# A change to a kernel

A Trainium2 kernel in raw Bass for eight cores. Each change is traced through the code before it is run; then its result is given, and at the end why.

## The inputs

From the reference program:

~~~python
kernel_name = 'mk_seq_postln_d1_jaxref_4096_8fc910'
def setup_inputs(seed: int = 0):
    np.random.seed(seed)
    _w = jnp.asarray
    def _L0_attn_setup():
        import jax, jax.numpy as jnp
        import numpy as np
        import math
        D_MODEL = 2048
        D_STATE = 16
        EXPAND = 2
        D_INNER = D_MODEL * EXPAND
        DT_RANK = math.ceil(D_MODEL / 16)
        BATCH, SEQ_LEN = (2, 512)
        key = jax.random.key(seed)
        ks = jax.random.split(key, 6)
        x = jax.random.normal(ks[0], (BATCH, SEQ_LEN, D_INNER), dtype=jnp.float32)
        A_log = jnp.log(jax.random.uniform(ks[1], (D_INNER, D_STATE), minval=0.5, maxval=16.0, dtype=jnp.float32))
        D = jnp.ones((D_INNER,), dtype=jnp.float32)
        x_proj_w = 0.02 * jax.random.normal(ks[2], (DT_RANK + 2 * D_STATE, D_INNER), dtype=jnp.float32)
        dt_init_std = DT_RANK ** (-0.5)
        dt_proj_w = jax.random.uniform(ks[3], (D_INNER, DT_RANK), minval=-dt_init_std, maxval=dt_init_std, dtype=jnp.float32)
        dt = jnp.exp(jax.random.uniform(ks[4], (D_INNER,), dtype=jnp.float32) * (math.log(0.1) - math.log(0.001)) + math.log(0.001))
        dt = jnp.clip(dt, 0.0001, None)
        dt_proj_b = dt + jnp.log(-jnp.expm1(-dt))
        return {'x': x, 'A_log': A_log, 'D': D, 'x_proj_w': x_proj_w, 'dt_proj_w': dt_proj_w, 'dt_proj_b': dt_proj_b}
    _L0_attn_in = _L0_attn_setup()
    def _L0_ffn_setup():
        import jax, jax.numpy as jnp
        import numpy as np
        QMAX = 127.0
        key = jax.random.key(seed)
        k1, k2 = jax.random.split(key)
        input_act = jax.random.normal(k1, (4, 2048, 4096), dtype=jnp.float32)
        weight = jax.random.normal(k2, (4096, 4096), dtype=jnp.float32) * 0.02
        return {'input_act': input_act, 'weight': weight}
    _L0_ffn_in = _L0_ffn_setup()
    _d = {
        "L0_attn_x": _L0_attn_in["x"],
        "L0_attn_A_log": _L0_attn_in["A_log"],
        "L0_attn_D": _L0_attn_in["D"],
        "L0_attn_x_proj_w": _L0_attn_in["x_proj_w"],
        "L0_attn_dt_proj_w": _L0_attn_in["dt_proj_w"],
        "L0_attn_dt_proj_b": _L0_attn_in["dt_proj_b"],
        "L0_ffn_weight": _L0_ffn_in["weight"],
    }
    _x0 = _d["L0_attn_x"]
    _d["L0_attn_x"] = jax.random.normal(jax.random.fold_in(jax.random.key(seed), 1), (4, 2048, 4096), dtype=_x0.dtype)
    del _x0
    return _d
~~~

## The kernel

This version passes the check below. Parts that the changes do not touch are left out, as marked.

~~~python
from contextlib import ExitStack
import numpy as np
import concourse.bass as bass
import concourse.mybir as mybir
from concourse.bass_utils import run_bass_kernel_spmd
F32 = mybir.dt.float32
BF16 = mybir.dt.bfloat16
F16 = mybir.dt.float16
AF = mybir.ActivationFunctionType
OP = mybir.AluOpType
AX = mybir.AxisListType
MAGIC = 1536.0
EPS = 1e-5
def _build(D, P, L, N, R):
    assert D == 4096 and P == 1024 and L == 1024 and N == 16 and R == 128
    T = P + L
    NT = D // 128
    G = NT * N
    NC8 = L // 128
    XP = R + 2 * N
    NB = D // 128
    NJ = D // 512
    nc = bass.Bass("TRN2", target_bir_lowering=False)
    def dram_in(name, shape, dt=F32):
        return nc.dram_tensor(name, shape, dt, kind="ExternalInput").ap()
    xT = dram_in("xT", [D, T])
    x_own = dram_in("x_own", [L, D])
    alog_in = dram_in("alog", [128, NT * N])
    dvec_in = dram_in("dvec", [128, NT])
    dtb_in = dram_in("dtb", [128, NT])
    xpw_in = dram_in("xpw", [128, NT * XP])
    dtw_in = dram_in("dtw", [R, D])
# ... lines 33 to 44 stand in the diff
            return es.enter_context(nc.semaphore(name))
        l_small, l_xw, l_dw = sem("l_small"), sem("l_xw"), sem("l_dw")
        l_x = [sem(f"l_x{k}") for k in range(4)]
        l_cst, l_C = sem("l_cst"), sem("l_C")
        l_xt = [sem(f"l_xt{k}") for k in range(2)]
        l_yst = [sem(f"l_yst{k}") for k in range(2)]
        l_xe = [sem(f"l_xe{k}") for k in range(2)]
# ... lines 52 to 66 stand in the diff
        v_z, v_nm, v_am, v_qs = sem("v_z"), sem("v_nm"), sem("v_am"), sem("v_qs")
        v_wam, v_wqs, v_ev = sem("v_wam"), sem("v_wqs"), sem("v_ev")
        v_tiny = sem("v_tiny")
        v_asc, v_fo, v_r = sem("v_asc"), sem("v_fo"), sem("v_r")
        v_var, v_n = sem("v_var"), sem("v_n")
        a_A, a_xc, a_dtin = sem("a_A"), sem("a_xc"), sem("a_dtin")
# ... lines 73 to 78 stand in the diff
        def sb(stack, name, cols, dt=F32, parts=128):
            return stack.enter_context(nc.sbuf_tensor(name, [parts, cols], dt))
        def pst(stack, name, cols, dt=F32):
# ... lines 82 to 87 stand in the diff
        damax = sb(es, "damax", NC8)
        dqs = sb(es, "dqs", NC8)
        dssq = sb(es, "dssq", NC8)
        dlnv = sb(es, "dlnv", NC8)
        drstd = sb(es, "drstd", NC8)
        asc = sb(es, "asc", NC8)
        wamax = sb(es, "wamax", NB)
        wrec = sb(es, "wrec", NB)
        wqs = sb(es, "wqs", NB)
        wsc = sb(es, "wsc", NB)
        rsum = sb(es, "rsum", NC8 * NJ)
        rssq = sb(es, "rssq", NC8 * NJ)
        fst = sb(es, "fst", NC8 * 8)
        esAD = ExitStack()
        dtin = sb(esAD, "dtin", T, BF16)
        dtw16 = sb(esAD, "dtw16", D, BF16)
# ... lines 104 to 110 left out
        dwf = sb(esX, "dwf", D)
        xld = [sb(esX, f"xld{k}", T) for k in range(4)]
        xb = [sb(esX, f"xb{k}", T, BF16) for k in range(4)]
        ps_dtin = pst(esX, "ps_dtin", T)
        ps_bc = pst(esX, "ps_bc", T)
# ... lines 116 to 121 left out
        Crep = sb(esD, "Crep", N * L, BF16)
# ... lines 123 to 129 left out
        x16 = [sb(esD, f"x16{k}", L, BF16) for k in range(2)]
        dD = [sb(esD, f"dD{k}", 128, BF16) for k in range(2)]
        Er = [sb(esD, f"Er{k}", P, BF16) for k in range(3)]
        dAr = [sb(esD, f"dAr{k}", L, BF16) for k in range(3)]
        hr = [sb(esD, f"hr{k}", L, BF16) for k in range(3)]
        gr = [sb(esD, f"gr{k}", L, BF16) for k in range(3)]
        carry = sb(esD, "carry", 2 * N)
        y16 = sb(esD, "y16", L, BF16)
        yT16 = [sb(esD, f"yT16{k}", L, BF16) for k in range(2)]
        ps_P = pst(esD, "ps_P", P)
        ps_O = pst(esD, "ps_O", L)
        ps_y = pst(esD, "ps_y", L)
        ps_dt = pst(esD, "ps_dt", 512)
        ps_tr = pst(esD, "ps_tr", 1024, BF16)
        esD.close()
        esAD.close()
        esF = ExitStack()
        xqT = sb(esF, "xqT", NT * L, BF16)
        slab = [sb(esF, f"slab{k}", NT * 512, BF16) for k in range(2)]
        Wn = [sb(esF, f"Wn{k}", D) for k in range(2)]
# ... lines 150 to 165 stand in the diff
                tr_at[("y", i - 1)] = len(tr_at)
            if i + 1 < NT:
# ... lines 168 to 177 stand in the diff
            sp.dma_start(out=xwf[:], in_=xpw_in[:]).then_inc(l_xw, 16)
            sp.dma_start(out=alog[:], in_=alog_in[:]).then_inc(l_small, 16)
            sp.dma_start(out=dtb[:], in_=dtb_in[:]).then_inc(l_small, 16)
# ... lines 181 to 186 stand in the diff
                    if i % 2 == 0:
                        sp.wait_ge(v_xc, (i - 4) // 2 + 1)
                    else:
                        sp.wait_ge(a_xc, (i - 4) // 2 + 1)
                sp.dma_start(out=xld[k][:], in_=xT[i * 128 : (i + 1) * 128, :]).then_inc(l_x[k], 16)
# ... lines 192 to 200 left out
            for q in range(4):
                sp.dma_start(
                    out=Crep[:, q * 4 * L : (q + 1) * 4 * L],
                    in_=bass.AP(c_hbm.tensor, q * 4 * L, [[0, 128], [1, 4 * L]]),
                ).then_inc(l_C, 16)
            for i in range(NT):
# ... lines 207 to 210 left out
                if i >= 1:
                    sp.wait_ge(a_tr, tr_at[("y", i - 1)] + 1)
                    sp.dma_start(
                        out=bass.AP(yT_hbm.tensor, (i - 1) * 128, [[D, 128], [128 * D, NC8], [1, 128]]),
# ... lines 215 to 218 left out
            sp.dma_start(
                out=bass.AP(yT_hbm.tensor, i * 128, [[D, 128], [128 * D, NC8], [1, 128]]),
# ... lines 221 to 225 left out
            def load_x(tt):
                if tt >= 2:
                    sp.wait_ge(l_dst[tt % 2], 16 * (tt // 2))
                    sp.wait_ge(a_q, tt - 1)
                sp.dma_start(out=xe[tt % 2], in_=x_own[tt * 128 : (tt + 1) * 128, :]).then_inc(l_xe[tt % 2], 16)
            def load_y(tt):
# ... lines 232 to 323 stand in the diff
        def _(pe):
            pe.wait_ge(v_xw, 1)
            for i in range(NT):
                if i % 2 == 0:
                    pe.wait_ge(v_xc, i // 2 + 1)
# ... lines 329 to 333 left out
                for c in range(T // 512):
                    mm = pe.matmul(ps_bc[0 : 2 * N, c * 512 : (c + 1) * 512],
                                   xw16[:, i * XP + R : (i + 1) * XP],
                                   xb[i % 4][:, c * 512 : (c + 1) * 512], start=(i == 0), stop=(i == NT - 1))
                mm.then_inc(p_xproj, 1)
            pe.wait_ge(v_bc, 1)
            for c in range(2 * NC8):
                mm = pe.matmul(ps_tr[:, c * 32 : (c + 1) * 32], bcS[:, c * 128 : (c + 1) * 128],
                               identb[0:32, 0:32], is_transpose=True, start=True, stop=True)
            mm.then_inc(p_bt, 1)
# ... lines 344 to 352 left out
            def transpose_u(i, half):
# ... lines 354 to 359 left out
                for c in range(NC8):
                    mm = pe.matmul(ps_tr[:, c * 128 : (c + 1) * 128],
                                   ubuf[:, half * P + c * 128 : half * P + (c + 1) * 128], identb[:],
                                   is_transpose=True, start=True, stop=True)
                mm.then_inc(p_tr, 1)
            def transpose_y(i):
                pe.wait_ge(a_tr, tr_at[("y", i)])
                pe.wait_ge(a_y, i + 1)
                for c in range(NC8):
                    mm = pe.matmul(ps_tr[:, c * 128 : (c + 1) * 128], y16[:, c * 128 : (c + 1) * 128],
                                   identb[:], is_transpose=True, start=True, stop=True)
                mm.then_inc(p_tr, 1)
            def dbx_prefix(g):
# ... lines 373 to 379 left out
                for c in range(NC8):
                    o = (n * NC8 + c) * 128
                    mm = pe.matmul(ps_P[:, c * 128 : (c + 1) * 128], uT[i % 2][:, c * 128 : (c + 1) * 128],
                                   diagP[:, o : o + 128], start=True, stop=True)
                mm.then_inc(p_P, 1)
            def dbx_own(g):
# ... lines 386 to 395 left out
                for c in range(NC8):
                    o = (n * NC8 + c) * 128
                    mm = pe.matmul(ps_O[:, c * 128 : (c + 1) * 128],
                                   uT[i % 2][:, P + c * 128 : P + (c + 1) * 128],
                                   diagO[:, o : o + 128], start=True, stop=True)
                mm.then_inc(p_O, 1)
            def sum_states(g):
# ... lines 403 to 412 left out
                for c in range(L // 512):
                    mm = pe.matmul(ps_y[:, c * 512 : (c + 1) * 512], identb[:],
                                   gr[g % 3][:, c * 512 : (c + 1) * 512], start=False, stop=(n == N - 1))
                mm.then_inc(p_ns, 1)
# ... lines 417 to 421 left out
            for g in range(G):
                i, n = divmod(g, N)
# ... lines 424 to 447 left out
            def transpose_q(tt, grp):
                k = kE(tt, grp)
                if grp == 0:
                    pe.wait_ge(a_q, tt + 1)
# ... lines 452 to 458 stand in the diff
                k = kW(b, grp)
                if grp == 0:
                    pe.wait_ge(a_wq, b + 1)
# ... lines 462 to 468 stand in the diff
                q = jg * NC8 + tt
                if jg == 0:
                    n = 16 + (2 * (tt - 3) if tt >= 4 else 0)
                    pe.wait_ge(v_ev, n)
                    pe.wait_ge(a_ev, n)
# ... lines 474 to 510 stand in the diff
                if i >= 4:
                    act.wait_ge(p_xproj, i - 3)
                act.activation(xb[i % 4][:], xld[i % 4][:], AF.Copy).then_inc(a_xc, 1)
            act.wait_ge(p_xproj, NT)
            act.activation(dtin[:, 0:1024], ps_dtin[:, 0:1024], AF.Copy).then_inc(a_dtin, 1)
            def exp_dt(i, c):
# ... lines 517 to 519 left out
                act.activation(ebuf[:, (c % 2) * 512 : (c % 2 + 1) * 512], ps_dt[:], AF.Exp,
                               bias=dtb[:, i : i + 1]).then_inc(a_exp, 1)
            def ln_dt(i, half):
                act.wait_ge(a_exp, 4 * i + 2 * half + 2)
                if half == 0:
                    act.activation(dts[i % 2][:, 0:P], ebuf[:], AF.Ln, bias=1.0,
                                   accum_out=tot[i % 2][:]).then_inc(a_ln, 1)
                else:
                    act.activation(dts[i % 2][:, P:T], ebuf[:], AF.Ln, bias=1.0).then_inc(a_ln, 1)
            def diag_D(i):
                if i >= 2:
                    act.wait_ge(p_ns, N * (i - 2) + 1)
                act.activation(dD[i % 2][:], identb[:], AF.Copy, scale=dvec[:, i : i + 1]).then_inc(a_dd, 1)
            def evac_u(i, half):
# ... lines 534 to 539 left out
                act.activation(uT[i % 2][:, half * P : (half + 1) * P], ps_tr[:], AF.Copy).then_inc(a_tr, 1)
            def evac_y(i):
# ... lines 542 to 544 left out
                act.activation(y16[:], ps_y[:], AF.Copy).then_inc(a_y, 1)
            def evac_yT(i):
# ... lines 547 to 549 left out
                act.activation(yT16[i % 2][:], ps_tr[:], AF.Copy).then_inc(a_tr, 1)
            def decay_prefix(g):
# ... lines 552 to 556 left out
                act.activation(Er[g % 3][:], dts[i % 2][:, 0:P], AF.Exp,
                               scale=A_sb[:, g : g + 1]).then_inc(a_E, 1)
            def decay_own(g):
# ... lines 560 to 564 left out
                act.activation(dAr[g % 3][:], dts[i % 2][:, P:T], AF.Exp,
                               scale=A_sb[:, g : g + 1]).then_inc(a_dA, 1)
# ... lines 567 to 581 left out
            for g in range(G):
                i, n = divmod(g, N)
# ... lines 584 to 601 left out
                        diag_D(i + 1)
                    if n == 13:
                        evac_u(i + 1, 1)
            evac_y(NT - 1)
# ... lines 606 to 614 stand in the diff
                               bias=eps_sb[:]).then_inc(a_rs, 1)
                act.wait_ge(a_rs, 2 * tt + 1)
# ... lines 617 to 628 stand in the diff
                dst = bass.AP(xqT, grp * 8 * L + tt * 128, [[NT * L, 128], [L, 8], [1, 128]])
                act.activation(dst, ps_T[k % 2][:].rearrange("p (a b) -> p a b", b=128), AF.Copy,
                               bias=-MAGIC).then_inc(a_ev, 1)
            def evac_W(b, grp):
                k = kW(b, grp)
                act.wait_ge(p_T, k + 1)
                if b >= 4 and b < 8:
                    act.wait_ge(l_dst[0], 16 * 4)
                    act.wait_ge(l_dst[1], 16 * 4)
# ... lines 638 to 648 stand in the diff
                quant_x(tt)
                quant_W(tt)
                evac_q(tt, 1)
# ... lines 652 to 684 stand in the diff
            def step(ins):
                ins.then_inc(v_tiny, 1)
                tiny[0] += 1
                v.wait_ge(v_tiny, tiny[0])
# ... lines 689 to 706 left out
            for n in range(N):
                for c in range(NC8):
                    o = (n * NC8 + c) * 128
                    ins = v.tensor_scalar_mul(diagP[:, o : o + 128], identb[:], BT[:, c * 32 + n : c * 32 + n + 1])
# ... lines 711 to 717 left out
            def reverse_sum(i):
                v.wait_ge(a_ln, 2 * i + 1)
                v.wait_ge(g_u, 2 * i + 1)
                nc.vector.tensor_tensor_scan(dts[i % 2][:, 0:P], ones[:], dts[i % 2][:, 0:P], tot[i % 2][:],
                                             OP.mult, OP.subtract).then_inc(v_R, 1)
            def last_state(g):
                v.wait_ge(a_E, g + 1)
                v.wait_ge(p_P, g + 1)
                nc.vector.scalar_tensor_tensor(Er[g % 3][:], Er[g % 3][:], 1.0, ps_P[:], OP.mult, OP.mult,
                                               accum_out=carry[:, g % 32 : g % 32 + 1]).then_inc(v_P, 1)
            def scan(g):
# ... lines 729 to 733 left out
                nc.vector.tensor_tensor_scan(hr[g % 3][:], dAr[g % 3][:], ps_O[:], carry[:, g % 32 : g % 32 + 1],
                                             OP.mult, OP.add).then_inc(v_O, 1)
# ... lines 736 to 745 left out
            def add_y(tt):
                v.wait_ge(l_xe[tt % 2], 16 * (tt // 2 + 1))
                v.wait_ge(l_ye, 16 * (tt + 1))
                nc.vector.scalar_tensor_tensor(xe[tt % 2], xe[tt % 2], 1.0, ye[:], OP.mult, OP.add,
                                               accum_out=zsum[:, tt : tt + 1]).then_inc(v_z, 1)
                v.wait_ge(v_z, tt + 1)
                v.tensor_scalar_mul(nmean[:, tt : tt + 1], zsum[:, tt : tt + 1], -1.0 / D).then_inc(v_nm, 1)
            def absmax_d(tt):
# ... lines 754 to 758 left out
                v.tensor_scalar_mul(dqs[:, tt : tt + 1], dqs[:, tt : tt + 1], 127.0).then_inc(v_qs, 1)
            def act_scale(tt):
                v.wait_ge(a_rs, 2 * tt + 2)
                nc.vector.scalar_tensor_tensor(asc[:, tt : tt + 1], damax[:, tt : tt + 1], 1.0 / 127.0,
                                               drstd[:, tt : tt + 1], OP.mult, OP.mult).then_inc(v_asc, 1)
            def absmax_W(b):
                v.wait_ge(l_W[b % 2], 16 * (b // 2 + 1))
                v.reduce_max(wamax[:, b : b + 1], Wn[b % 2][:], axis=AX.X,
                             apply_absolute_value=True).then_inc(v_wam, 1)
                v.wait_ge(v_wam, b + 1)
                step(v.reciprocal(wrec[:, b : b + 1], wamax[:, b : b + 1]))
                v.tensor_scalar_mul(wsc[:, b : b + 1], wamax[:, b : b + 1], 1.0 / 127.0)
                v.tensor_scalar_mul(wqs[:, b : b + 1], wrec[:, b : b + 1], 127.0).then_inc(v_wqs, 1)
            def evac_q(tt, grp):
                k = kE(tt, grp)
                v.wait_ge(p_T, k + 1)
                dst = bass.AP(xqT, grp * 8 * L + tt * 128, [[NT * L, 128], [L, 8], [1, 128]])
                v.tensor_scalar_add(dst, ps_T[k % 2][:].rearrange("p (a b) -> p a b", b=128),
                                    -MAGIC).then_inc(v_ev, 1)
            def evac_W(b, grp):
                k = kW(b, grp)
                v.wait_ge(p_T, k + 1)
                if b >= 4 and b < 8:
                    v.wait_ge(l_dst[0], 16 * 4)
                    v.wait_ge(l_dst[1], 16 * 4)
                dst = bass.AP(slab[(b // 4) % 2], grp * 8 * 512 + (b % 4) * 128, [[NT * 512, 128], [512, 8], [1, 128]])
                v.tensor_scalar_add(dst, ps_T[k % 2][:].rearrange("p (a b) -> p a b", b=128),
                                    -MAGIC).then_inc(v_ev, 1)
# ... lines 787 to 802 stand in the diff
                absmax_d(tt)
                if tt >= 1:
                    evac_q(tt - 1, 0)
                    evac_q(tt - 1, 2)
                    evac_W(tt - 1, 0)
                    evac_W(tt - 1, 2)
                    act_scale(tt - 1)
            for tt in range(4, 8):
# ... lines 811 to 813 left out
                if tt == 4:
                    evac_W(3, 0)
                    evac_W(3, 2)
                absmax_d(tt)
# ... lines 818 to 860 stand in the diff
            g_.wait_ge(l_dw, 16)
            g_.tensor_copy(dtw16[:], dwf[:]).then_inc(g_dw, 1)
            def make_u(i, half):
                g_.wait_ge(a_ln, 2 * i + half + 1)
                if half == 0:
                    g_.wait_ge(l_xt[i % 2], 16 * (i // 2 + 1))
                if i >= 1:
                    g_.wait_ge(p_tr, tr_at[("u", i - 1, half)] + 1)
                g_.tensor_tensor(ubuf[:, half * P : (half + 1) * P], dts[i % 2][:, half * P : (half + 1) * P],
                                 xt[i % 2][:, half * P : (half + 1) * P], OP.mult).then_inc(g_u, 1)
            def cast_x(i):
                if i >= 2:
                    g_.wait_ge(p_ns, N * (i - 2) + 1)
                g_.tensor_copy(x16[i % 2][:], xt[i % 2][:, P:T]).then_inc(g_x, 1)
# ... lines 875 to 877 left out
            g_.wait_ge(v_BT, 1)
            for n in range(8, N):
                for c in range(NC8):
                    o = (n * NC8 + c) * 128
                    k = (NC8 + c) * 32 + n
                    ins = g_.tensor_scalar(diagO[:, o : o + 128], identb[:], BT[:, k : k + 1], 1.0, OP.mult, OP.mult)
                ins.then_inc(g_dg, 1)
            g_.wait_ge(l_C, 64)
            for g in range(G):
                i, n = divmod(g, N)
                g_.wait_ge(v_O, g + 1)
                if g >= 3:
                    g_.wait_ge(p_ns, g - 2)
                g_.tensor_tensor(gr[g % 3][:], hr[g % 3][:], Crep[:, n * L : (n + 1) * L], OP.mult).then_inc(g_c, 1)
# ... lines 892 to 896 left out
                    if n == 10:
                        cast_x(i + 1)
            def centre(tt):
                g_.wait_ge(v_nm, tt + 1)
# ... lines 901 to 918 stand in the diff
           L0_attn_dt_proj_w, L0_attn_dt_proj_b, L0_ffn_weight):
    import ml_dtypes
    x = np.ascontiguousarray(np.asarray(L0_attn_x, dtype=np.float32))
    B, Tfull, Dm = x.shape
    A_log = np.asarray(L0_attn_A_log, np.float32)
    N = A_log.shape[1]
    R = np.asarray(L0_attn_dt_proj_w).shape[1]
    P = Tfull // 2
    L = Tfull // 2
    NT = Dm // 128
    key = (Dm, P, L, N, R)
    if key not in _NC_CACHE:
        _NC_CACHE[key] = _build(Dm, P, L, N, R)
    nc = _NC_CACHE[key]
    def by_tile(a):
        a = np.asarray(a, np.float32).reshape(NT, 128, -1)
        return np.ascontiguousarray(a.transpose(1, 0, 2).reshape(128, -1))
    alog = by_tile(A_log)
    dvec = by_tile(L0_attn_D)
    dtb = by_tile(L0_attn_dt_proj_b)
    xpw = by_tile(np.asarray(L0_attn_x_proj_w, np.float32).T)
    dtw = np.ascontiguousarray(np.asarray(L0_attn_dt_proj_w, np.float32).T)
# ... lines 941 to 946 stand in the diff
        xT = np.zeros((Dm, P + L), np.float32)
        if h == 1:
            xT[:, 0:P] = x[b, 0:P].T
        xT[:, P:] = x[b, h * L : (h + 1) * L].T
# ... lines 951 to 957 stand in the diff
    for c in range(8):
        b, h = c // 2, c % 2
        out[b, h * L : (h + 1) * L] = res.results[c]["out"]
    return out
~~~

## The check

Each version is built for the chip and then run in the instruction-level simulator with its race detector on. The run must end, and the outputs must be finite and agree with the reference within bounds. A version can fail by a data race, a semaphore race, a deadlock, NaN or inf, wrong values, a read of memory that it has not written, or a refusal by the build. The simulator fills memory that was never written with NaN and refuses most reads of bytes that still belong to an earlier tile. The race detector takes semaphore waits and drains, with what follows from them, as order. Queue order serves between TensorE's matmuls and transposes, except in the row-tile case below; on another engine it does not order a compute instruction's write after an earlier compute instruction's read, whatever the distance. It also counts as data races, when nothing orders them, two engines on one PSUM bank and 32-partition quadrant, reads included; two matmuls from different row tiles of one tiling mode into one bank and quadrant; and two Pool instructions in which different Q7 cores both read or both write the same 16 partitions, the cores being counted from each operand's start partition. A wait on an engine's compute instruction covers its earlier compute instructions. Most reads of SBUF or PSUM bytes last written under another tensor's name are refused, padding included.

## Change 1, to the kernel above

~~~diff
--- before.py
+++ after.py
@@ -33,12 +33,12 @@
     W_in = dram_in("W", [D, D])
     identb_in = dram_in("identb", [128, 128], BF16)
     identh_in = dram_in("identh", [128, 128], F16)
+    identf_in = dram_in("identf", [128, 128])
     out_hbm = nc.dram_tensor("out", [L, D], F32, kind="ExternalOutput").ap()
     c_hbm = nc.dram_tensor("c_st", [N, L], BF16).ap()
     yT_hbm = nc.dram_tensor("yT_st", [L, D], BF16).ap()
     d_hbm = nc.dram_tensor("d_st", [L, D], F32).ap()
     r_hbm = nc.dram_tensor("r_st", [L, D], F32).ap()
-    wsc_hbm = nc.dram_tensor("wsc_st", [D], F32).ap()
     es = ExitStack()
     with es:
         def sem(name):
@@ -52,15 +52,14 @@
         l_ye = sem("l_ye")
         l_dst = [sem(f"l_dst{k}") for k in range(2)]
         l_W = [sem(f"l_W{k}") for k in range(2)]
-        l_ws, l_wr = sem("l_ws"), [sem(f"l_wr{k}") for k in range(2)]
-        l_dch = [sem(f"l_dch{k}") for k in range(3)]
-        l_rst = [sem(f"l_rst{k}") for k in range(3)]
+        l_dch = [sem(f"l_dch{k}") for k in range(4)]
+        l_rst = [sem(f"l_rst{k}") for k in range(4)]
         l_rl = [sem(f"l_rl{k}") for k in range(4)]
         l_out = [sem(f"l_out{k}") for k in range(4)]
         p_xproj, p_bt = sem("p_xproj"), sem("p_bt")
         p_dtp, p_tr = sem("p_dtp"), sem("p_tr")
         p_P, p_O, p_ns = sem("p_P"), sem("p_O"), sem("p_ns")
-        p_T, p_F = sem("p_T"), sem("p_F")
+        p_T, p_F, p_w = sem("p_T"), sem("p_F"), sem("p_w")
         v_xw, v_xc, v_A, v_bc, v_dtin = sem("v_xw"), sem("v_xc"), sem("v_A"), sem("v_bc"), sem("v_dtin")
         v_BT, v_dg = sem("v_BT"), sem("v_dg")
         v_R, v_P, v_O = sem("v_R"), sem("v_P"), sem("v_O")
@@ -73,6 +72,7 @@
         a_exp, a_ln, a_dd = sem("a_exp"), sem("a_ln"), sem("a_dd")
         a_E, a_dA, a_y, a_tr = sem("a_E"), sem("a_dA"), sem("a_y"), sem("a_tr")
         a_ssq, a_rs, a_q = sem("a_ssq"), sem("a_rs"), sem("a_q")
+        a_wr = sem("a_wr")
         a_wq, a_ev, a_sq, a_fr = sem("a_wq"), sem("a_ev"), sem("a_sq"), sem("a_fr")
         g_dw, g_u, g_x, g_c = sem("g_dw"), sem("g_u"), sem("g_x"), sem("g_c")
         g_dg, g_d, g_eps = sem("g_dg"), sem("g_d"), sem("g_eps")
@@ -82,6 +82,7 @@
             return stack.enter_context(nc.psum_tensor(name, [128, cols], dt))
         identb = sb(es, "identb_sb", 128, BF16)
         identh = sb(es, "identh_sb", 128, F16)
+        identf = sb(es, "identf_sb", 128)
         eps_sb = sb(es, "eps_sb", 1)
         zsum = sb(es, "zsum", NC8)
         nmean = sb(es, "nmean", NC8)
@@ -150,16 +151,16 @@
         ye = sb(esF, "ye", D, BF16)
         qb = [sb(esF, f"qb{k}", D, F16) for k in range(2)]
         o16 = [sb(esF, f"o16{k}", 512, F16) for k in range(2)]
-        dch = [sb(esF, f"dch{k}", 512) for k in range(3)]
+        dch = [sb(esF, f"dch{k}", 512) for k in range(4)]
         wscR = [sb(esF, f"wscR{k}", 512) for k in range(2)]
         sqj = [sb(esF, f"sqj{k}", 512, BF16) for k in range(2)]
         ps_T = [pst(esF, f"ps_T{k}", 1024, F16) for k in range(2)]
-        ps_F = [pst(esF, f"ps_F{k}", 512) for k in range(6)]
+        ps_F = [pst(esF, f"ps_F{k}", 512) for k in range(5)]
+        ps_W = pst(esF, "ps_W", 512)
         esF.close()
         xe = [slab[1][:, k * 2 * D : (k + 1) * 2 * D].bitcast(F32) for k in range(2)]
-        wq16 = [Wn[k][:].bitcast(F16)[:, 0:D] for k in range(2)]
-        rl = [slab[0][:, k * 2 * D : (k + 1) * 2 * D].bitcast(F32) for k in range(2)]
-        rl += [Wn[k][:] for k in range(2)]
+        rl = [Wn[k][:] for k in range(2)]
+        rl += [slab[0][:, k * 2 * D : (k + 1) * 2 * D].bitcast(F32) for k in range(2)]
         tr_at = {("u", 0, 0): 0, ("u", 0, 1): 1}
         for i in range(NT):
             if i >= 1:
@@ -168,10 +169,14 @@
                 tr_at[("u", i + 1, 0)] = len(tr_at)
                 tr_at[("u", i + 1, 1)] = len(tr_at)
         tr_at[("y", NT - 1)] = len(tr_at)
+        def sE(tt):
+            return 2 * tt if tt < 4 else tt + 4
+        def sW(b):
+            return 2 * b + 1 if b < 4 else b + 8
         def kE(tt, grp):
-            return 8 * tt + grp if tt < 4 else 32 + 4 * (tt - 4) + grp
+            return 4 * sE(tt) + grp
         def kW(b, grp):
-            return 8 * b + 4 + grp if b < 4 else 48 + 4 * (b - 4) + grp
+            return 4 * sW(b) + grp
         blk = es.enter_context(nc.Block())
         @blk.sync
         def _(sp):
@@ -181,6 +186,7 @@
             sp.dma_start(out=dvec[:], in_=dvec_in[:]).then_inc(l_small, 16)
             sp.dma_start(out=identb[:], in_=identb_in[:]).then_inc(l_small, 16)
             sp.dma_start(out=identh[:], in_=identh_in[:]).then_inc(l_small, 16)
+            sp.dma_start(out=identf[:], in_=identf_in[:]).then_inc(l_small, 16)
             for i in range(NT):
                 k = i % 4
                 if i >= 4:
@@ -232,92 +238,31 @@
                 if tt >= 1:
                     sp.wait_ge(v_z, tt)
                 sp.dma_start(out=ye[:], in_=yT_hbm[tt * 128 : (tt + 1) * 128, :]).then_inc(l_ye, 16)
-            def load_W(b):
-                if b >= 2:
-                    sp.wait_ge(p_T, kW(b - 2, 3) + 1)
-                sp.dma_start(out=Wn[b % 2][:], in_=W_in[b * 128 : (b + 1) * 128, :]).then_inc(l_W[b % 2], 16)
-            def store_wsc(b):
-                sp.wait_ge(v_wqs, b + 1)
-                sp.dma_start(out=bass.AP(wsc_hbm.tensor, b * 128, [[1, 128], [1, 1]]),
-                             in_=wsc[:, b : b + 1]).then_inc(l_ws, 16)
-            def load_wscR(jg):
-                sp.wait_ge(l_ws, 16 * 4 * (jg + 1))
-                if jg >= 2:
-                    sp.wait_ge(v_fo, 8 * (jg - 1))
-                sp.dma_start(out=wscR[jg % 2][:],
-                             in_=bass.AP(wsc_hbm.tensor, jg * 512, [[0, 128], [1, 512]])).then_inc(l_wr[jg % 2], 16)
-            def load_dch(q):
-                jg, tt = divmod(q, NC8)
-                if q >= 3:
-                    sp.wait_ge(l_rst[q % 3], 16 * (q // 3))
-                    sp.wait_ge(a_sq, q - 2)
-                sp.wait_ge(l_dst[tt % 2], 16 * (tt // 2 + 1))
-                sp.dma_start(out=dch[q % 3][:],
-                             in_=bass.AP(d_hbm.tensor, tt * 128 * D + jg * 512, [[D, 128], [1, 512]])
-                             ).then_inc(l_dch[q % 3], 16)
+            def load_r(tt):
+                q = NC8 * (NJ - 2) + tt
+                sp.wait_ge(l_rst[q % 4], 16 * (q // 4 + 1))
+                if tt < 2:
+                    sp.wait_ge(a_wq, NB)
+                elif tt < 4:
+                    sp.wait_ge(p_F, NC8 * (NJ - 1))
+                else:
+                    sp.wait_ge(l_out[tt % 4], 16)
+                sp.dma_start(out=rl[tt % 4][:, 0 : D - 512],
+                             in_=r_hbm[tt * 128 : (tt + 1) * 128, 0 : D - 512]).then_inc(l_rl[tt % 4], 16)
             load_x(0)
             sp.wait_ge(l_yst[0], 16 * (NT // 2))
             sp.wait_ge(l_yst[1], 16 * (NT // 2))
             load_y(0)
-            load_W(0)
-            load_x(1)
-            load_W(1)
+            for b in range(2):
+                sp.dma_start(out=Wn[b][:], in_=W_in[b * 128 : (b + 1) * 128, :]).then_inc(l_W[b], 16)
+                if b == 0:
+                    load_x(1)
             load_y(1)
-            load_x(2)
-            load_y(2)
-            store_wsc(0)
-            load_W(2)
-            load_x(3)
-            load_y(3)
-            store_wsc(1)
-            load_W(3)
-            load_x(4)
-            load_y(4)
-            store_wsc(2)
-            store_wsc(3)
-            load_wscR(0)
-            load_dch(0)
-            load_x(5)
-            load_y(5)
-            load_dch(1)
-            load_x(6)
-            load_y(6)
-            load_dch(2)
-            load_x(7)
-            load_y(7)
-            load_W(4)
-            load_W(5)
-            for q in range(NC8 * NJ):
-                jg, tt = divmod(q, NC8)
-                if jg == 0:
-                    if tt == 4:
-                        store_wsc(4)
-                    if tt == 5:
-                        store_wsc(5)
-                        load_W(6)
-                    if tt == 6:
-                        store_wsc(6)
-                        load_W(7)
-                    if tt == 7:
-                        store_wsc(7)
-                        load_wscR(1)
-                        load_W(8)
-                        load_W(9)
-                if q + 3 < NC8 * NJ:
-                    load_dch(q + 3)
-                if jg >= 1 and jg + 1 < NJ and tt % 2 == 1:
-                    b = 4 * (jg + 1) + tt // 2
-                    store_wsc(b)
-                    if b + 2 < NB:
-                        load_W(b + 2)
-                    if tt == 7:
-                        load_wscR(jg + 1)
+            for tt in range(2, NC8):
+                load_x(tt)
+                load_y(tt)
             for tt in range(NC8):
-                q = NC8 * (NJ - 1) + tt
-                sp.wait_ge(l_rst[q % 3], 16 * (q // 3 + 1))
-                if tt >= 4:
-                    sp.wait_ge(l_out[tt % 4], 16)
-                sp.dma_start(out=rl[tt % 4], in_=r_hbm[tt * 128 : (tt + 1) * 128, :]).then_inc(l_rl[tt % 4], 16)
+                load_r(tt)
             for k in range(4):
                 sp.wait_ge(l_out[k], 32)
         @blk.tensor
@@ -452,7 +397,7 @@
                 free_T(k)
                 for c in range(8):
                     o = (grp * 8 + c) * 128
-                    mm = pe.matmul(ps_T[k % 2][:, c * 128 : (c + 1) * 128], qb[tt % 2][:, o : o + 128], identh[:],
+                    mm = pe.matmul(ps_T[k % 2][:, c * 128 : (c + 1) * 128], qb[sE(tt) % 2][:, o : o + 128], identh[:],
                                    is_transpose=True, start=True, stop=True)
                 mm.then_inc(p_T, 1)
             def transpose_W(b, grp):
@@ -462,7 +407,7 @@
                 free_T(k)
                 for c in range(8):
                     o = (grp * 8 + c) * 128
-                    mm = pe.matmul(ps_T[k % 2][:, c * 128 : (c + 1) * 128], wq16[b % 2][:, o : o + 128], identh[:],
+                    mm = pe.matmul(ps_T[k % 2][:, c * 128 : (c + 1) * 128], qb[sW(b) % 2][:, o : o + 128], identh[:],
                                    is_transpose=True, start=True, stop=True)
                 mm.then_inc(p_T, 1)
             def ffn(jg, tt):
@@ -474,37 +419,51 @@
                 elif tt == 0:
                     pe.wait_ge(v_ev, 24 + 8 * jg)
                     pe.wait_ge(a_ev, 24 + 8 * jg)
-                if q >= 6:
-                    pe.wait_ge(v_fo, q - 5)
+                if q >= 5:
+                    pe.wait_ge(v_fo, q - 4)
                 for kt in range(NT):
-                    mm = pe.matmul(ps_F[q % 6][:], xqT[:, kt * L + tt * 128 : kt * L + (tt + 1) * 128],
+                    mm = pe.matmul(ps_F[q % 5][:], xqT[:, kt * L + tt * 128 : kt * L + (tt + 1) * 128],
                                    slab[jg % 2][:, kt * 512 : (kt + 1) * 512], start=(kt == 0), stop=(kt == NT - 1))
                 mm.then_inc(p_F, 1)
+            def spread_scale(jg):
+                pe.wait_ge(v_wqs, 4 * jg + 4)
+                if jg >= 1:
+                    pe.wait_ge(a_wr, jg)
+                for c in range(4):
+                    b = 4 * jg + c
+                    mm = pe.matmul(ps_W[:, c * 128 : (c + 1) * 128], wsc[:, b : b + 1].to_broadcast([128, 128]),
+                                   identf[:], is_transpose=True, start=True, stop=True)
+                mm.then_inc(p_w, 1)
             for tt in range(4):
                 for grp in range(4):
                     transpose_q(tt, grp)
                 for grp in range(4):
                     transpose_W(tt, grp)
+            spread_scale(0)
             for tt in range(4):
                 ffn(0, tt)
                 for grp in range(4):
                     transpose_q(4 + tt, grp)
             for tt in range(4, 8):
-                ffn(0, tt)
                 for grp in range(4):
                     transpose_W(tt, grp)
+                if tt == 7:
+                    spread_scale(1)
+                ffn(0, tt)
             for jg in range(1, NJ):
                 for tt in range(NC8):
-                    ffn(jg, tt)
                     if jg + 1 < NJ:
                         b = 4 * (jg + 1) + tt // 2
                         transpose_W(b, 2 * (tt % 2))
                         transpose_W(b, 2 * (tt % 2) + 1)
+                        if tt == 7:
+                            spread_scale(jg + 1)
+                    ffn(jg, tt)
         @blk.scalar
         def _(act):
             act.add_instruction(mybir.InstLoadActFuncSet(
                 name=nc.get_next_instruction_name(), act_func_set_id=6))
-            act.wait_ge(l_small, 16 * 5)
+            act.wait_ge(l_small, 16 * 6)
             act.activation(alog[:], alog[:], AF.Exp).then_inc(a_A, 1)
             for i in range(1, NT, 2):
                 act.wait_ge(l_x[i % 4], 16 * (i // 4 + 1))
@@ -606,9 +565,9 @@
             evac_yT(NT - 1)
             def row_scale(tt):
                 act.wait_ge(g_d, tt + 1)
-                if tt >= 2:
-                    act.wait_ge(p_T, kE(tt - 2, 3) + 1)
-                act.activation(qb[tt % 2][:].bitcast(BF16), xe[tt % 2], AF.Square,
+                if sE(tt) >= 2:
+                    act.wait_ge(p_T, 4 * (sE(tt) - 1))
+                act.activation(qb[sE(tt) % 2][:].bitcast(BF16), xe[tt % 2], AF.Square,
                                accum_out=dssq[:, tt : tt + 1]).then_inc(a_ssq, 1)
                 act.wait_ge(a_ssq, tt + 1)
                 act.activation(dlnv[:, tt : tt + 1], dssq[:, tt : tt + 1], AF.Ln, scale=1.0 / D,
@@ -617,12 +576,18 @@
                 act.activation(drstd[:, tt : tt + 1], dlnv[:, tt : tt + 1], AF.Exp, scale=-0.5).then_inc(a_rs, 1)
             def quant_x(tt):
                 act.wait_ge(v_qs, tt + 1)
-                act.activation(qb[tt % 2][:], xe[tt % 2], AF.Copy, scale=dqs[:, tt : tt + 1],
+                act.activation(qb[sE(tt) % 2][:], xe[tt % 2], AF.Copy, scale=dqs[:, tt : tt + 1],
                                bias=MAGIC).then_inc(a_q, 1)
             def quant_W(b):
                 act.wait_ge(v_wqs, b + 1)
-                act.activation(wq16[b % 2], Wn[b % 2][:], AF.Copy, scale=wqs[:, b : b + 1],
+                if sW(b) >= 2:
+                    act.wait_ge(p_T, 4 * (sW(b) - 1))
+                act.activation(qb[sW(b) % 2][:], Wn[b % 2][:], AF.Copy, scale=wqs[:, b : b + 1],
                                bias=MAGIC).then_inc(a_wq, 1)
+                if b + 2 < NB:
+                    act.wait_ge(a_wq, b + 1)
+                    act.dma_start(out=Wn[b % 2][:],
+                                  in_=W_in[(b + 2) * 128 : (b + 3) * 128, :]).then_inc(l_W[b % 2], 16)
             def evac_q(tt, grp):
                 k = kE(tt, grp)
                 act.wait_ge(p_T, k + 1)
@@ -638,11 +603,27 @@
                 dst = bass.AP(slab[(b // 4) % 2], grp * 8 * 512 + (b % 4) * 128, [[NT * 512, 128], [512, 8], [1, 128]])
                 act.activation(dst, ps_T[k % 2][:].rearrange("p (a b) -> p a b", b=128), AF.Copy,
                                bias=-MAGIC).then_inc(a_ev, 1)
+            def scale_rows(jg):
+                act.wait_ge(p_w, jg + 1)
+                if jg >= 2:
+                    act.wait_ge(v_fo, NC8 * (jg - 1))
+                act.activation(wscR[jg % 2][:], ps_W[:], AF.Copy).then_inc(a_wr, 1)
             def square_r(q):
+                jg, tt = divmod(q, NC8)
                 act.wait_ge(v_r, q + 1)
                 if q >= 2:
                     act.wait_ge(a_sq, q - 1)
-                act.activation(sqj[q % 2][:], dch[q % 3][:], AF.Square, accum_out=rssq[:, q : q + 1]).then_inc(a_sq, 1)
+                src = rl[tt % 4][:, D - 512 : D] if jg == NJ - 1 else dch[q % 4][:]
+                act.activation(sqj[q % 2][:], src, AF.Square, accum_out=rssq[:, q : q + 1]).then_inc(a_sq, 1)
+            def final_scale(tt):
+                f = tt * 8
+                act.wait_ge(v_var, tt + 1)
+                act.activation(fst[:, f + 4 : f + 5], fst[:, f + 3 : f + 4], AF.Ln, bias=eps_sb[:]).then_inc(a_fr, 1)
+                act.wait_ge(a_fr, 2 * tt + 1)
+                act.activation(fst[:, f + 5 : f + 6], fst[:, f + 4 : f + 5], AF.Exp, scale=-0.5).then_inc(a_fr, 1)
+            def store_out(tt):
+                act.wait_ge(v_n, tt + 1)
+                act.dma_start(out=out_hbm[tt * 128 : (tt + 1) * 128, :], in_=rl[tt % 4]).then_inc(l_out[tt % 4], 16)
             act.wait_ge(g_eps, 1)
             for tt in range(4):
                 row_scale(tt)
@@ -652,33 +633,40 @@
                 evac_q(tt, 3)
                 evac_W(tt, 1)
                 evac_W(tt, 3)
+            scale_rows(0)
             for tt in range(4):
                 row_scale(4 + tt)
                 quant_x(4 + tt)
                 evac_q(4 + tt, 1)
                 evac_q(4 + tt, 3)
                 square_r(tt)
+            quant_W(4)
             for tt in range(4, 8):
-                quant_W(tt)
                 evac_W(tt, 1)
                 evac_W(tt, 3)
+                if tt == 7:
+                    scale_rows(1)
+                quant_W(tt + 1)
                 square_r(tt)
             for jg in range(1, NJ):
                 for tt in range(NC8):
+                    q = jg * NC8 + tt
                     if jg + 1 < NJ:
                         b = 4 * (jg + 1) + tt // 2
-                        if tt % 2 == 0:
-                            quant_W(b)
                         evac_W(b, 2 * (tt % 2) + 1)
-                    square_r(jg * NC8 + tt)
-            for tt in range(NC8):
-                f = tt * 8
-                act.wait_ge(v_var, tt + 1)
-                act.activation(fst[:, f + 4 : f + 5], fst[:, f + 3 : f + 4], AF.Ln, bias=eps_sb[:]).then_inc(a_fr, 1)
-                act.wait_ge(a_fr, 2 * tt + 1)
-                act.activation(fst[:, f + 5 : f + 6], fst[:, f + 4 : f + 5], AF.Exp, scale=-0.5).then_inc(a_fr, 1)
-                act.wait_ge(v_n, tt + 1)
-                act.dma_start(out=out_hbm[tt * 128 : (tt + 1) * 128, :], in_=rl[tt % 4]).then_inc(l_out[tt % 4], 16)
+                        if tt == 7:
+                            scale_rows(jg + 1)
+                        if tt % 2 == 1 and b + 1 < NB:
+                            quant_W(b + 1)
+                    square_r(q)
+                    if jg == NJ - 1:
+                        if tt >= 1:
+                            final_scale(tt - 1)
+                        if tt >= 2:
+                            store_out(tt - 2)
+            final_scale(NC8 - 1)
+            store_out(NC8 - 2)
+            store_out(NC8 - 1)
         @blk.vector
         def _(v):
             tiny = [0]
@@ -787,16 +775,41 @@
             def ffn_out(q):
                 jg, tt = divmod(q, NC8)
                 if tt == 0:
-                    v.wait_ge(l_wr[jg % 2], 16 * (jg // 2 + 1))
+                    v.wait_ge(a_wr, jg + 1)
                 if jg == 0:
                     v.wait_ge(v_asc, tt + 1)
                 v.wait_ge(p_F, q + 1)
-                nc.vector.scalar_tensor_tensor(o16[q % 2][:], ps_F[q % 6][:], asc[:, tt : tt + 1], wscR[jg % 2][:],
+                nc.vector.scalar_tensor_tensor(o16[q % 2][:], ps_F[q % 5][:], asc[:, tt : tt + 1], wscR[jg % 2][:],
                                                OP.mult, OP.mult).then_inc(v_fo, 1)
-                v.wait_ge(l_dch[q % 3], 16 * (q // 3 + 1))
+                v.wait_ge(l_dch[q % 4], 16 * (q // 4 + 1))
                 v.wait_ge(v_fo, q + 1)
-                nc.vector.scalar_tensor_tensor(dch[q % 3][:], dch[q % 3][:], drstd[:, tt : tt + 1], o16[q % 2][:],
+                dst = dch[q % 4][:]
+                if jg == NJ - 1:
+                    dst = rl[tt % 4][:, D - 512 : D]
+                    if tt < 2:
+                        v.wait_ge(a_wq, NB)
+                    elif tt < 4:
+                        v.wait_ge(p_F, NC8 * (NJ - 1))
+                    else:
+                        v.wait_ge(l_out[tt % 4], 16)
+                nc.vector.scalar_tensor_tensor(dst, dch[q % 4][:], drstd[:, tt : tt + 1], o16[q % 2][:],
                                                OP.mult, OP.add, accum_out=rsum[:, q : q + 1]).then_inc(v_r, 1)
+            def final_stats(tt):
+                f = tt * 8
+                v.wait_ge(v_r, NC8 * (NJ - 1) + tt + 1)
+                v.wait_ge(a_sq, NC8 * (NJ - 1) + tt + 1)
+                step(v.reduce_sum(fst[:, f : f + 1], bass.AP(rsum, tt, [[NC8 * NJ, 128], [NC8, NJ]]), axis=AX.X))
+                step(v.tensor_scalar_mul(fst[:, f : f + 1], fst[:, f : f + 1], 1.0 / D))
+                step(v.reduce_sum(fst[:, f + 1 : f + 2], bass.AP(rssq, tt, [[NC8 * NJ, 128], [NC8, NJ]]), axis=AX.X))
+                step(v.tensor_tensor(fst[:, f + 2 : f + 3], fst[:, f : f + 1], fst[:, f : f + 1], OP.mult))
+                nc.vector.scalar_tensor_tensor(fst[:, f + 3 : f + 4], fst[:, f + 1 : f + 2], 1.0 / D,
+                                               fst[:, f + 2 : f + 3], OP.mult, OP.subtract).then_inc(v_var, 1)
+            def final_norm(tt):
+                f = tt * 8
+                v.wait_ge(a_fr, 2 * tt + 2)
+                v.wait_ge(l_rl[tt % 4], 16 * (tt // 4 + 1))
+                v.tensor_scalar(rl[tt % 4], rl[tt % 4], fst[:, f : f + 1], fst[:, f + 5 : f + 6],
+                                OP.subtract, OP.mult).then_inc(v_n, 1)
             for tt in range(4):
                 add_y(tt)
                 absmax_W(tt)
@@ -818,43 +831,33 @@
                 act_scale(tt - 1)
                 if tt >= 5:
                     ffn_out(tt - 5)
+            absmax_W(4)
             evac_q(7, 0)
             evac_q(7, 2)
             act_scale(7)
-            absmax_W(4)
             ffn_out(3)
             for tt in range(4, 8):
-                ffn_out(tt)
+                absmax_W(tt + 1)
                 evac_W(tt, 0)
                 evac_W(tt, 2)
-                absmax_W(tt + 1)
+                ffn_out(tt)
             for jg in range(1, NJ):
                 for tt in range(NC8):
                     q = jg * NC8 + tt
                     if jg + 1 < NJ:
                         b = 4 * (jg + 1) + tt // 2
-                        if tt % 2 == 1 and b + 1 < NB:
+                        evac_W(b, 2 * (tt % 2))
+                        if tt % 2 == 0 and b + 1 < NB:
                             absmax_W(b + 1)
-                        ffn_out(q)
-                        evac_W(b, 2 * (tt % 2))
-                    else:
-                        ffn_out(q)
-            for tt in range(NC8):
-                f = tt * 8
-                v.wait_ge(v_r, NC8 * (NJ - 1) + tt + 1)
-                v.wait_ge(a_sq, NC8 * (NJ - 1) + tt + 1)
-                step(v.reduce_sum(fst[:, f : f + 1], bass.AP(rsum, tt, [[NC8 * NJ, 128], [NC8, NJ]]), axis=AX.X))
-                step(v.tensor_scalar_mul(fst[:, f : f + 1], fst[:, f : f + 1], 1.0 / D))
-                step(v.reduce_sum(fst[:, f + 1 : f + 2], bass.AP(rssq, tt, [[NC8 * NJ, 128], [NC8, NJ]]), axis=AX.X))
-                step(v.tensor_tensor(fst[:, f + 2 : f + 3], fst[:, f : f + 1], fst[:, f : f + 1], OP.mult))
-                nc.vector.scalar_tensor_tensor(fst[:, f + 3 : f + 4], fst[:, f + 1 : f + 2], 1.0 / D,
-                                               fst[:, f + 2 : f + 3], OP.mult, OP.subtract).then_inc(v_var, 1)
-            for tt in range(NC8):
-                f = tt * 8
-                v.wait_ge(a_fr, 2 * tt + 2)
-                v.wait_ge(l_rl[tt % 4], 16 * (tt // 4 + 1))
-                v.tensor_scalar(rl[tt % 4], rl[tt % 4], fst[:, f : f + 1], fst[:, f + 5 : f + 6],
-                                OP.subtract, OP.mult).then_inc(v_n, 1)
+                    ffn_out(q)
+                    if jg == NJ - 1:
+                        if tt >= 1:
+                            final_stats(tt - 1)
+                        if tt >= 2:
+                            final_norm(tt - 2)
+            final_stats(NC8 - 1)
+            final_norm(NC8 - 2)
+            final_norm(NC8 - 1)
         @blk.gpsimd
         def _(g_):
             g_.memset(eps_sb[:], EPS).then_inc(g_eps, 1)
@@ -901,18 +904,34 @@
                 g_.tensor_scalar(xe[tt % 2], xe[tt % 2], 1.0, nmean[:, tt : tt + 1], OP.mult, OP.add).then_inc(g_d, 1)
                 g_.wait_ge(g_d, tt + 1)
                 g_.dma_start(out=d_hbm[tt * 128 : (tt + 1) * 128, :], in_=xe[tt % 2]).then_inc(l_dst[tt % 2], 16)
+            def load_dch(q):
+                jg, tt = divmod(q, NC8)
+                if q >= 4:
+                    g_.wait_ge(l_rst[q % 4], 16 * (q // 4))
+                    g_.wait_ge(a_sq, q - 3)
+                g_.wait_ge(l_dst[tt % 2], 16 * (tt // 2 + 1))
+                g_.dma_start(out=dch[q % 4][:],
+                             in_=bass.AP(d_hbm.tensor, tt * 128 * D + jg * 512, [[D, 128], [1, 512]])
+                             ).then_inc(l_dch[q % 4], 16)
             def store_r(q):
                 jg, tt = divmod(q, NC8)
                 g_.wait_ge(v_r, q + 1)
                 g_.dma_start(out=bass.AP(r_hbm.tensor, tt * 128 * D + jg * 512, [[D, 128], [1, 512]]),
-                             in_=dch[q % 3][:]).then_inc(l_rst[q % 3], 16)
-            for tt in range(5):
+                             in_=dch[q % 4][:]).then_inc(l_rst[q % 4], 16)
+            for tt in range(4):
                 centre(tt)
-            for tt in range(5, 8):
+            for q in range(3):
+                load_dch(q)
+            for tt in range(4, 8):
                 centre(tt)
-                store_r(tt - 5)
+                if tt >= 5:
+                    store_r(tt - 5)
+                load_dch(tt - 1)
             for q in range(3, NC8 * NJ):
-                store_r(q)
+                if q < NC8 * (NJ - 1):
+                    store_r(q)
+                if q + 4 < NC8 * NJ and q + 4 > 6:
+                    load_dch(q + 4)
     return nc
 _NC_CACHE = {}
 def kernel(L0_attn_x, L0_attn_A_log, L0_attn_D, L0_attn_x_proj_w,
@@ -941,6 +960,7 @@
     Wm = np.ascontiguousarray(np.asarray(L0_ffn_weight, np.float32))
     identb = np.eye(128, dtype=np.float32).astype(ml_dtypes.bfloat16)
     identh = np.eye(128, dtype=np.float16)
+    identf = np.eye(128, dtype=np.float32)
     in_maps = []
     for c in range(8):
         b, h = c // 2, c % 2
@@ -951,7 +971,7 @@
         in_maps.append({
             "xT": xT, "x_own": np.ascontiguousarray(x[b, h * L : (h + 1) * L]),
             "alog": alog, "dvec": dvec, "dtb": dtb, "xpw": xpw, "dtw": dtw, "W": Wm,
-            "identb": identb, "identh": identh,
+            "identb": identb, "identh": identh, "identf": identf,
         })
     res = run_bass_kernel_spmd(nc, in_maps, core_ids=list(range(8)))
     out = np.empty((B, Tfull, Dm), np.float32)
~~~

### Trace

1. The hunks, in order.
 - DRAM: `identf` is added as an input and `wsc_st` removed.
 - Semaphores: `l_ws`/`l_wr` go; `l_dch` and `l_rst` grow to 4; `p_w` and `a_wr` are new.
 - SBUF and PSUM: `identf` (512 B) is added and `dch` goes from 3 to 4; `ps_F` goes from 6 to 5 banks and `ps_W` is new; `wq16` is dropped; the `rl` order becomes Wn, then slab[0].
 - Slots: `sE` and `sW` are new, `kE` and `kW` are redefined, and `qb` is shared by x and W.
 - SP: the W, wsc, wscR and dch loads go; `load_r` reads 3584 columns.
 - PE: `spread_scale` is new, and W transposes come before `ffn`.
 - ACT: W loads, `scale_rows`, `final_scale` and `store_out` are added.
 - Vector: the last column group writes `rl`; the final statistics are interleaved.
 - Pool: `load_dch` moves here, and `store_r` is skipped for the last group.
 - Host: `identf` is supplied.

2. Space. PSUM is 2 (`ps_T`) + 5 + 1 = 8 banks. The last SBUF phase is 65536 (`xqT`) + 65536 (`slab`) + 32768 (`Wn`) + 8192 (`ye`) + 16384 (`qb`) + 2048 (`o16`) + 8192 (`dch`) + 4096 (`wscR`) + 2048 (`sqj`) = 204800. The `es` tensors add about 2.6 KB, for about 207400 of about 212,800 usable. It fits. The scan phase grows by 512 B only, and its total is partly left out.

3. Slot numbering. sE gives 0,2,4,6,8..11 and sW gives 1,3,5,7,12.., so kE(4,0)=32 and kW(4,0)=48, as before. The PE order q(0),W(0),...,q(3),W(3),q(4..7),W(4..) counts up without a gap.

4. Is `qb` overwritten too early? `quant_W(b)` waits `p_T` at `4 * (sW(b) - 1)`. For b=1 (s=3) that is 8, so s=0 and s=1 are transposed, and s=1 was the last user of qb[1]. For b=4 (s=12) it is 44, covering s=10. `row_scale(4)` (s=8) waits 28, covering s=6. The wait count closes each case.

5. W loads from ACT. `act.wait_ge(a_wq, b + 1)` stands before the DMA into Wn[b%2], so the quantising read is complete. Vector's `reduce_max` read comes before `v_wqs`, which `quant_W` waited on. `l_W[0]` takes 16 from SP and then one DMA at a time, matching `16 * (b // 2 + 1)`.

6. `spread_scale`. Stationary data[k,i]=wsc[k] against the identity gives out[i,j]=wsc[j] on every partition, the row that `wscR` needs. It is fp32 in and fp32 out; the PSUM page of the Trainium skill says transposes write the input dtype. Four pieces with start=True in one bank clear bits only and keep the data. wsc is written before the `v_wqs` increment on the same engine. `identf` is the sixth `l_small` load; ACT waits 16*6, and PE reaches it through `a_q`. Other `l_small` waits, if any, are in lines left out.

7. `ps_W` and `wscR` reuse. PE waits `a_wr` at jg before rewriting. `scale_rows(2)` waits `v_fo` 8, after the readers of group 0. `ffn_out` waits `a_wr` at jg+1. With five `ps_F` banks, q=5 waits `v_fo` 1, as it should.

8. First dch trips on Pool. After centre(0..3), load_dch(0..2) wait only on `l_dst` values that the issued stores reach (16, 16, 32). At tt=5 centre(5) and store_r(0) come first, then load_dch(4) waits l_rst[0]≥16, `a_sq`≥1 and l_dst[0]≥48. Vector's ffn_out(0) follows absmax_d(5), which centre(5) serves; ACT's square_r(0) needs evac_q(4,3) and that `v_r`. No cycle. At tt=7, load_dch(6) needs square_r(2), which comes after row_scale(6) and centre(6). That is reachable.

9. Group 0, second half. Vector does absmax_W(5), evac_W(4), ffn_out(4); PE does W(4), then ffn(0,4); ACT does quant_W(4), evac_W(4), quant_W(5), square_r(4). absmax_W(6) needs the load after quant_W(4), already issued. At tt=7, spread_scale(1) needs `v_wqs` 8, which absmax_W(7) gave at tt=6. This part proceeds.

10. Middle dch trip. At q=20 Pool runs store_r(20), the sixth store on l_rst[0], reaching 96. load_dch(24) waits `16 * (24 // 4)` = 96 and `a_sq` 21. Satisfied.

11. Last dch trips. NJ = 4096//512 = 8, so NC8*(NJ-1) = 56. The loop says `if q < NC8 * (NJ - 1): store_r(q)`, hence q=56..63 store nothing. At q=52: store_r(52) is number 14 on l_rst[0], value 224; load_dch(56) waits 16*14 = 224, satisfied. q=53..55 do the same for 57..59.
 At q=56 store_r is skipped, but `q + 4 < NC8 * NJ` (60 < 64) holds, so load_dch(60) runs `g_.wait_ge(l_rst[q % 4], 16 * (q // 4))` = l_rst[0] ≥ 16*15 = 240.

12. Can anything else raise l_rst[0]? The only increment is `.then_inc(l_rst[q % 4], 16)` in `store_r`. The stores on that index are q=0,4,...,52, fourteen of them: 224 is the maximum. The 240 is never reached. Pool stops there, l_dch[0] stays at 15*16 = 240, and ffn_out(60) waits `16 * (60 // 4 + 1)` = 256 for ever. Vector, then ACT, which waits on `v_r` in square_r(60), stop behind it. SP stops too: `load_r(4)` waits `l_out[0]`, and store_out(0) does run, but load_x-style progress past the remaining outputs needs tiles 4 to 7, which Vector never finishes.

13. Remaining places. `load_r(0)` waits l_rst[0] ≥ 16*13 = 208, reached. The rl writes for tt<2 wait `a_wq` NB, for tt 2 and 3 `p_F` 56 (group 6 was slab[0]'s last reader), and for tt≥4 `l_out` 16. The column slices of `load_r` and `ffn_out` are disjoint. No race appears before the hang.

14. Weighing. Reuse of `qb`, `Wn`, `ps_W` and `wscR` is covered by counts. The one fault found is load_dch(60), whose wait of 240 still assumes the fifteenth store that the last group no longer makes. It is independent of timing, so the run is expected to stop with Pool at that wait.

Verdict before the run: it deadlocks (chance of passing: 3 in 100).

### Result

The version deadlocked.

~~~text
DeadlockException: Deadlock detected!
simulate(): machine quiescent with 5 timeline(s) still parked — deadlock:
  Core 0: PL is stuck at I-27891 (EventSemaphore, just before kernel.py:913): l_rst0 (Sem124) is 224 and must be >= 240. Everything found on this core that adds to it has run; PL I-27868 (DMACopy, kernel.py:919) is the last in program order.
  Core 0: DVE is stuck at I-25532 (EventSemaphore, just before kernel.py:795): l_dch0 (Sem120) is 240 and must be >= 256. PL I-27894 (DMACopy, kernel.py:913) would add 16, but comes 3 instructions after I-27891, where PL is stuck.
  Core 0: PE is stuck at I-27915 (EventSemaphore, just after kernel.py:425): barrier_Pool_Activation_PE_DVE_SP_release (Sem97) is 0 and must be >= 1. PL I-27922 (EventSemaphore) would add 4, but comes 19 instructions after I-27891, where PL is stuck.
  Core 0: ACT is stuck at I-20180 (EventSemaphore, just before kernel.py:617): v_r (Sem166) is 60 and must be >= 61. DVE I-25535 (TensorScalarPtr, kernel.py:795) would add 1, but comes 3 instructions after I-25532, where DVE is stuck; 3 more instructions would add to it.
  Core 0: SP is stuck at I-310 (EventSemaphore, just before kernel.py:250): l_out2 (Sem134) is 0 and must be >= 16. ACT I-20188 (DMACopy, kernel.py:626) would add 16, but comes 8 instructions after I-20180, where ACT is stuck; 1 more instruction would add to it.
~~~

## Trying a fix

Step 12 of the trace found this: Pool's wait for l_rst0 at 240 is load_dch(60), and 224 is fourteen stores. The same guard fails for q=61 to 63. The repair caps the count at the stores made; a_sq still protects the slot.

~~~diff
--- before.py
+++ after.py
@@ -908,5 +908,5 @@
                 jg, tt = divmod(q, NC8)
                 if q >= 4:
-                    g_.wait_ge(l_rst[q % 4], 16 * (q // 4))
+                    g_.wait_ge(l_rst[q % 4], 16 * min(q // 4, NC8 * (NJ - 1) // 4))
                     g_.wait_ge(a_sq, q - 3)
                 g_.wait_ge(l_dst[tt % 2], 16 * (tt // 2 + 1))
~~~

The cap is 14, so loads 60 to 63 wait for 224, and earlier loads keep their counts. For load 60, a_sq at 57 follows v_r at 57, so ffn_out(56) has read dch[0]. The later tiles wait for l_out at 16, which store_out(0) to store_out(3) can supply in time. The remaining risk is a race or wrong value in the last four tiles, which never ran, or one reported only at the end. Chance of passing: 88 in 100.

The patched version passed the check.

The simulator finds no stuck wait and no race behind the old stop; the patched version was not run on a chip. The patch cures the fault and gives up no part of the change: load 56 already waited for 224, so the capped wait adds no order, and `a_sq` guards the slot. The forecast's "the last four tiles, which never ran" is too wide: PE had finished all their matmuls and stood at the closing barrier.

## Why change 1 failed

A wait above the sum of all increments never ends; this is arithmetic from the code. In the kernel before the change, `store_r` ran for every q, so each load that reused a slot had a matching store to wait for. In the last group the slot's only reader is the Vector instruction that raises `v_r`; `square_r` reads `rl`, and its own wait on `v_r` carries that order into `a_sq`. A chip would hang as well (not run).

The trace in hindsight. Steps 11 and 12 decided it, with the skipped stores and the count they leave.

Step 12 is false on SP: progress "needs tiles 4 to 7, which Vector never finishes". SP passes `load_r(4)` and `load_r(5)` and stops at `load_r(6)` on `l_out2`. That wants `store_out(2)`, for tile 2, which stands behind `square_r(60)` on ACT; `final_norm(2)` likewise stands behind `ffn_out(60)`. Step 1 overstates one hunk: SP still issues the first two W loads, into `Wn[0]` and `Wn[1]`, and only the later ones move to ACT, as step 5 has it.

The build had already settled the open doubt of step 2, space; the patched version settles in the simulator those of step 6: the fp32 transpose and the `l_small` waits in left-out lines.

To carry over. When a change skips a store for the last group of a ring buffer, recount every wait on that store's semaphore for the slot's later uses, through the final trip.
